# A change to a kernel

A Trainium2 kernel in raw Bass. Each change is traced through the code before it is run; then its result is given, and at the end why.

## The inputs

The reference program's inputs, by name, type and shape:

~~~text
L0_attn_a_x: float32 [4, 2048, 256]
L0_attn_a_Wq: float32 [256, 256]
L0_attn_a_Wk: float32 [256, 256]
L0_attn_a_Wv: float32 [256, 256]
L0_attn_a_Wo: float32 [256, 256]
L0_attn_b_Wq: float32 [256, 256]
L0_attn_b_bq: float32 [256]
L0_attn_b_Wk: float32 [256, 256]
L0_attn_b_bk: float32 [256]
L0_attn_b_Wv: float32 [256, 256]
L0_attn_b_bv: float32 [256]
L0_ffn_W_r: float32 [256, 256]
L0_ffn_W_k: float32 [256, 256]
L0_ffn_W_v: float32 [256, 256]
L0_ffn_mu_r: float32 [256]
L0_ffn_mu_k: float32 [256]
~~~

## The kernel

This version passes the check below. Parts that the changes do not touch are left out, as marked.

~~~python
from contextlib import ExitStack
import concourse.bass as bass
from concourse import mybir
F32 = mybir.dt.float32
BF16 = mybir.dt.bfloat16
ALU = mybir.AluOpType
ACT = mybir.ActivationFunctionType
AX = mybir.AxisListType
P = 128
B, T, C = 4, 2048, 256
H, D = 16, 16
CH = C // P
NK = 4
TC = T // NK
NJ = TC // P
G = 4
HG = H // G
VW = 32
# ... lines 19 to 24 stand in the diff
NPROD = len(Q_PART) * D
POS_STEP = 256
NPOS = T // POS_STEP * 3 + 3
FULL_ROWS = NPROD + NPOS + 3
BAND_ROWS = NPROD + 3
def start_at_one(eng, *semaphores):
    for s in semaphores:
        eng.sem_inc(s, 1)
def over_batches(eng, body):
    with eng.Fori(0, B - 1) as b:
        body(b, False)
    body(B - 1, True)
def project(nc, stage, consts, x, wq, wk, wv, bias, qk_parts, v_rows):
    with ExitStack() as ctx:
        def sb(name, shape, dt=F32):
            return ctx.enter_context(nc.sbuf_tensor(f"{stage}_{name}", shape, dt))
        def sem(name):
            return ctx.enter_context(nc.semaphore(f"{stage}_{name}"))
        def psum(name, shape):
# ... lines 44 to 53 left out
        held = sb("held", [P, 1])
# ... lines 55 to 131 left out
        def _(pool):
# ... lines 133 to 143 left out
            def norm(c, k):
                pool.wait_ge(aggr_done, c + 1)
                pool.tensor_tensor(vareps[:, k % 2], meanvar[:, k % 2, :, 1], eps[:], ALU.add).then_inc(vareps_done, 1)
# ... lines 147 to 169 left out
        def _(dve):
# ... lines 171 to 176 left out
            def norm(c, k, turn):
# ... lines 178 to 181 left out
                dve.memset(held[:], 0.0)
# ... lines 183 to 186 left out
                if not (isinstance(c, int) and c == 0):
# ... lines 188 to 195 left out
            def body(b, last):
                for k in range(NK):
# ... lines 198 to 200 left out
                    for i in range(4):
                        dve.wait_ge(qk_ready, 4 * c + i + 1)
                        dve.wait_ge(low_done, 1 + 4 * c)
                        dve.tensor_scalar(full[:, i], pQK[:, i], qk_bias[:, i // 2, i % 2:i % 2 + 1],
                                          0.25 if i < 2 else 1.0, ALU.add, ALU.mult).then_inc(full_done, 1)
                    for n in range(2):
# ... lines 207 to 209 left out
                        for j in range(2):
                            op = dve.tensor_tensor(
                                vst[:, k % 2, 2 * n + j, :, 0:D], pV[:, n, j].rearrange("p (h d) -> p h d", d=D),
                                v_bias[:].rearrange("p (h d) -> p h d", d=D), ALU.add)
                        op.then_inc(v_done, 1)
            over_batches(dve, body)
        @block.scalar
        def _(act):
            def copy_T(c, k):
                for h in range(CH):
                    act.wait_ge(xT_ready, 1 + 2 * c + h + 1)
                    if h == 0 and not (isinstance(c, int) and c == 0):
                        act.wait_ge(v_ready, 1 + 2 * (c - 1))
                    act.activation(xnT[:, k % 2, h], pT[:, h], ACT.Copy).then_inc(xnT_done, 1)
            copy_T(0, 0)
            def body(b, last):
                for k in range(NK):
                    c = b * NK + k
                    def high(i):
                        act.wait_ge(full_done, 1 + 4 * c + i + 1)
                        act.wait_ge(qk_stored[i], 1 + 16 * c)
                        act.activation(parts[:, i, 0], full[:, i], ACT.Copy).then_inc(high_done, 1)
                    def mid(i):
# ... lines 233 to 244 stand in the diff
            start_at_one(pe, xT_ready, v_ready)
            pe.wait_ge(w_loaded, 16 * n_w)
            def transpose(c, k):
                pe.wait_ge(xn_done, c + 1)
                pe.wait_ge(xnT_done, 2 * c)
                for h in range(CH):
                    for j in range(NJ):
                        last = pe.transpose(pT[:, h, j * P:(j + 1) * P], xn[:, k % 2, j, h * P:(h + 1) * P], ident[:])
                    last.then_inc(xT_ready, 1)
            transpose(0, 0)
            def body(b, last):
                for k in range(NK):
                    c = b * NK + k
                    pe.wait_ge(xnT_done, 2 * c + 2)
                    pe.wait_ge(full_done, 1 + 4 * c)
                    for i in range(4):
                        for h in range(CH):
                            mm = pe.matmul(pQK[:, i], w_sb[i // 2][:, h, i % 2 * P:(i % 2 + 1) * P],
                                           xnT[:, k % 2, h], start=(h == 0), stop=(h == CH - 1))
                        mm.then_inc(qk_ready, 1)
# ... lines 265 to 267 left out
                    for n in range(2):
                        for j in range(2):
                            t = 2 * n + j
                            for h in range(CH):
                                mm = pe.matmul(pV[:, n, j], xnT[:, k % 2, h, t * P:(t + 1) * P],
                                               w_sb[2][:, h], start=(h == 0), stop=(h == CH - 1))
                        mm.then_inc(v_ready, 1)
            over_batches(pe, body)
UNIT = [(q, t) for q in range(NK) for t in range(NJ * (q + 1))]
UNITS = len(UNIT)
CHUNK_ENDS = [NJ * (q + 1) * (q + 2) // 2 - 1 for q in range(NK)]
def unit_width(u):
    q, t = UNIT[u]
    return TC - max(0, t * P - q * TC)
def piece_width(i):
    h, t, s = PIECES[i]
    return min(TC, (t + 1) * P - s * TC)
def alternate(order):
    half = len(order) // 2
    return [i for pair in zip(order[half:][::-1], order[:half]) for i in pair]
def shares(unit_costs, piece_costs, by):
    whole, total, seen, done, out = sum(unit_costs[:by]), sum(piece_costs), 0, 0, []
    for u, cost in enumerate(unit_costs):
        seen += cost
        while done < len(piece_costs) and (sum(piece_costs[:done + 1]) <= total * seen / whole or u >= by - 1):
            done += 1
# ... lines 294 to 302 stand in the diff
def aux_count(n, q, flipped):
    return AUX * n + 1 + q + flipped
def attend_full(nc, stage, consts, qk_parts, v_rows, o_rows):
    with ExitStack() as ctx:
        def sb(name, shape, dt=F32):
            return ctx.enter_context(nc.sbuf_tensor(f"{stage}_{name}", shape, dt))
        def sem(name):
            return ctx.enter_context(nc.semaphore(f"{stage}_{name}"))
        def psum(name, shape):
            return ctx.enter_context(nc.psum_tensor(f"{stage}_{name}", shape, F32))
        q_op = [sb(f"q_op{g}", [FULL_ROWS, HG, T], BF16) for g in range(G)]
        k_op = [sb(f"k_op{g}", [FULL_ROWS, HG, T], BF16) for g in range(G)]
        v_sb = [sb(f"v_sb{i}", [P, TILES, HG, VW]) for i in range(2)]
        probs = sb("probs", [P, 2, HG, TC])
        ident = sb("ident", [P, P])
        identb = sb("identb", [P, P], BF16)
        mask_q = sb("mask_q", [P, P], BF16)
        mask_k = sb("mask_k", [P, P], BF16)
        maxes = sb("maxes", [P, HG, TILES, NK])
        negmax = sb("negmax", [P, P])
        max_rest = sb("max_rest", [HG * TILES, 2, P])
        max_parts = sb("max_parts", [HG * TILES, 3, P], BF16)
# ... lines 325 to 327 left out
        pS = psum("pS", [P, 2, 2, TC])
        pM = psum("pM", [P, 2, TC])
        pO = psum("pO", [P, TC])
        pX = psum("pX", [P, NJ, HG, VW])
        c_loaded = sem("c_loaded")
        qk_loaded = [sem(f"qk_loaded{g}") for g in range(G)]
        v_loaded = [sem(f"v_loaded{i}") for i in range(2)]
        max_loaded = sem("max_loaded")
        maxes_set = sem("maxes_set")
        s_ready = sem("s_ready")
        p_ready = sem("p_ready")
        p_used = sem("p_used")
        m_ready = sem("m_ready")
        m_used = sem("m_used")
        negmax_done = sem("negmax_done")
        split_step = sem("split_step")
        o_copied = sem("o_copied")
        aux_ready = sem("aux_ready")
        aux_free = sem("aux_free")
# ... lines 347 to 352 stand in the diff
            start_at_one(sp, o_stored)
            def load_qk(b, g):
                heads = slice(g * HG * D, (g + 1) * HG * D)
                for s in range(6):
                    for n, (dst, part) in enumerate(((q_op, Q_PART), (k_op, K_PART))):
                        sp.dma_start(dst[g][s * D:(s + 1) * D], qk_parts[n, b, part[s], heads].rearrange(
                            "(h d) t -> d h t", d=D)).then_inc(qk_loaded[g], 16)
                sp.dma_start(q_op[g][NPROD:NPROD + NPOS], consts["slopes"][g * HG:(g + 1) * HG].rearrange(
                    "h r t -> r h t")).then_inc(qk_loaded[g], 16)
            def load_v(b, g):
                sp.dma_start(v_sb[g % 2][:].rearrange("p t h d -> p t (h d)"),
                             v_rows[b, W:W + T, g * HG:(g + 1) * HG].rearrange("(t p) h d -> p t (h d)", p=P)
                             ).then_inc(v_loaded[g % 2], 16)
            for dst, name in ((ident, "ident"), (identb, "identb"), (mask_q, "mask_q"),
                              (mask_k, "mask_k")):
                sp.dma_start(dst[:], consts[name]).then_inc(c_loaded, 16)
            for g in range(G):
                for half in range(2):
                    sp.dma_start(k_op[g][NPROD:FULL_ROWS, 2 * half:2 * half + 2], consts["positions"].rearrange(
                        "r (a t) -> r a t", a=1).to_broadcast([NPOS + 3, 2, T])).then_inc(c_loaded, 16)
# ... lines 373 to 378 left out
            def store_max(n, g):
                sp.wait_ge(split_step, 4 * n + 4)
                for s in range(3):
                    row = FULL_ROWS - 3 + s
                    sp.dma_start(q_op[g][row:row + 1].rearrange("r h (t q) -> r (h t) q", q=P),
                                 max_parts[:, s]).then_inc(max_loaded, 16)
            store_max(0, 0)
            def body(b, last):
                for g in range(G):
                    n = b * G + g
                    for q in range(NK):
                        flipped = q == NK - 1 and not (last and g == G - 1)
                        if flipped:
                            store_max(n + 1, (g + 1) % G)
                        sp.wait_ge(aux_free, aux_count(n, q, flipped) + 1)
                        store_heads(sp, o_rows, o_norm, o_stored, b, g, q)
                    sp.wait_ge(p_used, UNITS * (n + 1) + 2)
                    if not last:
                        load_qk(b + 1, g)
                    if not (last and g >= 2):
                        load_v(b + (g + 2) // G, (g + 2) % G)
            over_batches(sp, body)
            sp.wait_ge(o_stored, 1 + 16 * B * G * NK)
# ... lines 402 to 423 stand in the diff
                pe.transpose(flat(pX)[:, 0:P], negmax[:], ident[:]).then_inc(aux_ready, 1)
            def turn_sums(n, q, flipped):
                pe.wait_ge(o_copied, 1 + NK * n + q + 1)
                pe.wait_ge(aux_free, aux_count(n, q, flipped))
                for j in range(NJ):
                    mm = pe.transpose(flat(pX)[:, j * P:(j + 1) * P], o_sb[:, j * P:(j + 1) * P], ident[:])
                mm.then_inc(aux_ready, 1)
            def scores(n, g, u, pair):
                q, t = UNIT[u]
                lo = max(0, t * P - q * TC)
                pe.wait_ge(p_ready, 2 * (UNITS * n + u) + pair + 1)
                for a in range(2):
                    h = 2 * pair + a
                    diag = t * P >= q * TC
                    mm = pe.matmul(pS[:, pair, a, lo:TC], k_op[g][:, h, t * P:(t + 1) * P],
                                   q_op[g][:, h, q * TC + lo:(q + 1) * TC], start=True, stop=not diag)
                    if diag:
                        mm = pe.matmul(pS[:, pair, a, lo:lo + P], identb[:], mask_k[:], start=False, stop=True)
                mm.then_inc(s_ready, 1)
            def values(n, g, u):
                q, t = UNIT[u]
                lo = max(0, t * P - q * TC)
                pe.wait_ge(p_ready, 2 * (UNITS * n + u + 1) + 2)
                if t == 0:
                    pe.wait_ge(o_copied, 1 + NK * n + q)
                for h in range(HG):
                    mm = pe.matmul(pO[VW * h:VW * (h + 1), lo:TC], v_sb[g % 2][:, t, h], probs[:, u % 2, h, lo:TC],
                                   start=(t == 0), stop=(u in CHUNK_ENDS))
# ... lines 452 to 458 stand in the diff
                    g, u = divmod(at, UNITS)
                    n = b * G + g
                    ahead = not (last and g == G - 1)
                    todo = []
                    if g < G:
                        if u == 0:
                            pe.wait_ge(max_loaded, 48 * (n + 1))
                            pe.wait_ge(v_loaded[g % 2], 16 * (b * 2 + g // 2 + 1))
                            if ahead:
                                pe.wait_ge(qk_loaded[(g + 1) % G], 16 * N_QK * (b + (g + 1) // G + 1))
                        todo = list(unit_pieces(u, PIECES_BY)) if ahead else []
                        cuts = [round(len(todo) * f) for f in (0, 0.2, 0.6)]
                        scores(n, g, u, 0)
                        for i in todo[cuts[0]:cuts[1]]:
                            piece(n + 1, (g + 1) % G, i)
                        scores(n, g, u, 1)
                        for i in todo[cuts[1]:cuts[2]]:
                            piece(n + 1, (g + 1) % G, i)
                        todo = todo[cuts[2]:]
                    if 1 <= at <= G * UNITS:
                        past, v = divmod(at - 1, UNITS)
                        values(b * G + past, past, v)
                    for i in todo:
                        piece(n + 1, (g + 1) % G, i)
                    if at >= 2 and (at - 2) % UNITS in CHUNK_ENDS:
                        past, v = divmod(at - 2, UNITS)
                        q = CHUNK_ENDS.index(v)
                        turn_sums(b * G + past, q, q == NK - 1 and not (last and past == G - 1))
                    if ahead and g < G and u == FLIP_AT:
                        flip_maxima(n + 1, aux_count(n, NK - 1, 0))
            over_batches(pe, body)
        @block.scalar
        def _(act):
            act.sem_inc(p_ready, 2)
            def body(b, last):
                for g in range(G):
                    n = b * G + g
                    for u in range(UNITS):
                        q, t = UNIT[u]
                        lo = max(0, t * P - q * TC)
                        act.wait_ge(p_used, UNITS * n + u + 1)
                        for pair in range(2):
                            act.wait_ge(s_ready, 2 * (UNITS * n + u) + pair + 1)
                            act.activation(probs[:, u % 2, 2 * pair:2 * pair + 2, lo:TC], pS[:, pair, :, lo:TC],
                                           ACT.Exp).then_inc(p_ready, 1)
            over_batches(act, body)
# ... lines 505 to 515 stand in the diff
                                  negate=True).then_inc(negmax_done, 1)
            def split_maxima(n, uses):
# ... lines 518 to 524 stand in the diff
                dve.wait_ge(p_used, UNITS * n + CHUNK_ENDS[q] + 1 + 2)
                dve.tensor_copy(o_sb[:], pO[:]).then_inc(o_copied, 1)
            def body(b, last):
                for at in range(G * UNITS + 2):
                    g, u = divmod(at, UNITS)
                    n = b * G + g
# ... lines 531 to 537 stand in the diff
                    if at >= 2 and (at - 2) % UNITS in CHUNK_ENDS:
                        past, v = divmod(at - 2, UNITS)
                        q = CHUNK_ENDS.index(v)
                        normalise(dve, b * G + past, q, q == NK - 1 and not (last and past == G - 1),
                                  pX, inv, o_norm, aux_ready, inv_done, o_stored, aux_free)
                    if ahead and u == MAX_AT:
                        finish_maxima(n + 1)
                    if ahead and u == FLIP_AT:
                        split_maxima(n + 1, aux_count(n, NK - 1, 0))
            over_batches(dve, body)
def flat(psum):
    return psum[:].rearrange("p j h d -> p (j h d)")
def normalise(dve, n, q, flipped, pX, inv, o_norm, aux_ready, inv_done, o_stored, aux_free):
    dve.wait_ge(aux_ready, aux_count(n, q, flipped) + 1)
    dve.reciprocal(inv[:], pX[:, :, :, D:D + 1]).then_inc(inv_done, 1)
    dve.wait_ge(inv_done, NK * n + q + 1)
    dve.wait_ge(o_stored, 1 + 16 * (NK * n + q))
    dve.tensor_tensor(o_norm[:], pX[:, :, :, 0:D], inv[:].to_broadcast([P, NJ, HG, D]), ALU.mult
                      ).then_inc(aux_free, 1)
def store_heads(sp, o_rows, o_norm, o_stored, b, g, q):
    sp.dma_start(o_rows[b, q * TC:(q + 1) * TC, g * HG * D:(g + 1) * HG * D].rearrange("(j p) c -> p j c", p=P),
                 o_norm[:].rearrange("p j h d -> p j (h d)")).then_inc(o_stored, 16)
def split_rows(dve, n, uses, pX, max_parts, max_rest, aux_ready, aux_free, max_loaded, split_step):
    flipped = flat(pX)[0:HG * TILES, 0:P]
    dve.wait_ge(aux_ready, uses + 1)
    dve.wait_ge(max_loaded, 48 * n)
    dve.tensor_copy(max_parts[:, 0], flipped).then_inc(split_step, 1)
    dve.wait_ge(split_step, 4 * n + 1)
    dve.tensor_tensor(max_rest[:, 0], flipped, max_parts[:, 0], ALU.subtract).then_inc(aux_free, 1)
    dve.wait_ge(aux_free, uses + 1)
    dve.tensor_copy(max_parts[:, 1], max_rest[:, 0]).then_inc(split_step, 1)
    dve.wait_ge(split_step, 4 * n + 2)
    dve.tensor_tensor(max_rest[:, 1], max_rest[:, 0], max_parts[:, 1], ALU.subtract).then_inc(split_step, 1)
    dve.wait_ge(split_step, 4 * n + 3)
# ... lines 572 to 578 stand in the diff
RING = 4
def attend_band(nc, stage, consts, qk_parts, v_rows, o_rows):
    with ExitStack() as ctx:
        def sb(name, shape, dt=F32):
            return ctx.enter_context(nc.sbuf_tensor(f"{stage}_{name}", shape, dt))
        def sem(name):
            return ctx.enter_context(nc.semaphore(f"{stage}_{name}"))
        def psum(name, shape):
            return ctx.enter_context(nc.psum_tensor(f"{stage}_{name}", shape, F32))
        q_op = [sb(f"q_op{g}", [BAND_ROWS, HG, T], BF16) for g in range(G)]
        k_op = [sb(f"k_op{g}", [BAND_ROWS, HG, W + T + W], BF16) for g in range(G)]
        v_sb = [sb(f"v_sb{i}", [P, KT, HG, VW]) for i in range(2)]
# ... lines 591 to 598 stand in the diff
        max_parts = sb("max_parts", [HG * TILES, 3, P], BF16)
        o_sb = sb("o_sb", [P, TC])
        inv = sb("inv", [P, NJ, HG, 1])
        o_norm = sb("o_norm", [P, NJ, HG, D])
        pS = psum("pS", [P, 2, HG, 2 * P])
        pM = psum("pM", [P, 2, 2, 2 * P])
        pO = psum("pO", [P, TC])
        pX = psum("pX", [P, NJ, HG, VW])
        c_loaded = sem("c_loaded")
        pads_set = sem("pads_set")
        qk_loaded = [sem(f"qk_loaded{g}") for g in range(G)]
        v_loaded = [sem(f"v_loaded{i}") for i in range(2)]
        max_loaded = sem("max_loaded")
        s_ready = sem("s_ready")
        p_ready = sem("p_ready")
        o_ready = sem("o_ready")
        m_ready = sem("m_ready")
        m_used = sem("m_used")
        negmax_done = sem("negmax_done")
        split_step = sem("split_step")
        o_copied = sem("o_copied")
        aux_ready = sem("aux_ready")
        aux_free = sem("aux_free")
# ... lines 622 to 627 stand in the diff
            start_at_one(sp, o_stored)
            def load_qk(b, g):
                heads = slice(g * HG * D, (g + 1) * HG * D)
                for s in range(6):
                    sp.dma_start(q_op[g][s * D:(s + 1) * D], qk_parts[0, b, Q_PART[s], heads].rearrange(
                        "(h d) t -> d h t", d=D)).then_inc(qk_loaded[g], 16)
                    sp.dma_start(k_op[g][s * D:(s + 1) * D, :, W:W + T], qk_parts[1, b, K_PART[s], heads].rearrange(
                        "(h d) t -> d h t", d=D)).then_inc(qk_loaded[g], 16)
            def load_v(b, g):
                sp.dma_start(v_sb[g % 2][:].rearrange("p t h d -> p t (h d)"),
                             v_rows[b, :, g * HG:(g + 1) * HG].rearrange("(t p) h d -> p t (h d)", p=P)
                             ).then_inc(v_loaded[g % 2], 16)
            for dst, name in ((ident, "ident"), (identb, "identb"), (mask_q, "band_q"),
                              (mask_k, "band_k")):
                sp.dma_start(dst[:], consts[name]).then_inc(c_loaded, 16)
            for g in range(G):
                sp.dma_start(k_op[g][NPROD:BAND_ROWS, :, W:W + T], consts["positions"][NPOS:NPOS + 3].rearrange(
                    "r (a t) -> r a t", a=1).to_broadcast([3, HG, T])).then_inc(c_loaded, 16)
            load_qk(0, 0)
# ... lines 647 to 651 left out
            def store_max(n, g):
                sp.wait_ge(split_step, 4 * n + 4)
                for s in range(3):
                    row = BAND_ROWS - 3 + s
                    sp.dma_start(q_op[g][row:row + 1].rearrange("r h (t q) -> r (h t) q", q=P),
                                 max_parts[:, s]).then_inc(max_loaded, 16)
            store_max(0, 0)
            def body(b, last):
                for g in range(G):
# ... lines 661 to 664 left out
                            store_max(n + 1, (g + 1) % G)
                        sp.wait_ge(aux_free, aux_count(n, q, flipped) + 1)
                        store_heads(sp, o_rows, o_norm, o_stored, b, g, q)
                    sp.wait_ge(o_ready, 1 + TILES * (n + 1))
                    if not last:
                        load_qk(b + 1, g)
                    if not (last and g >= 2):
                        load_v(b + (g + 2) // G, (g + 2) % G)
            over_batches(sp, body)
            sp.wait_ge(o_stored, 1 + 16 * B * G * NK)
        @block.gpsimd
        def _(pool):
            pool.memset(negmax[:, HG * TILES:], 0.0)
            for g in range(G):
                pool.memset(k_op[g][:, :, 0:W], 0.0)
                last = pool.memset(k_op[g][:, :, W + T:], 0.0)
            last.then_inc(pads_set, 1)
        @block.tensor
        def _(pe):
# ... lines 684 to 699 stand in the diff
                pe.transpose(flat(pX)[:, 0:P], negmax[:], ident[:]).then_inc(aux_ready, 1)
            def turn_sums(n, q, flipped):
                pe.wait_ge(o_copied, 1 + NK * n + q + 1)
                pe.wait_ge(aux_free, aux_count(n, q, flipped))
                for j in range(NJ):
                    mm = pe.transpose(flat(pX)[:, j * P:(j + 1) * P], o_sb[:, j * P:(j + 1) * P], ident[:])
                mm.then_inc(aux_ready, 1)
            def scores(n, g, j):
                lo, hi = (P if j == 0 else 0), (P if j == KT - 1 else 2 * P)
                edge = 0 if j == 0 else 2 if j == KT - 1 else 1
                pe.wait_ge(p_ready, KT * n + j + 1)
                for h in range(HG):
                    if h % 2 == 0:
                        pe.matmul(pS[:, (g * KT + j) % 2, h:h + 2, lo:hi], identb[:], mask_k[:, edge, :, lo:hi],
                                  start=True, stop=False)
                    mm = pe.matmul(pS[:, (g * KT + j) % 2, h, lo:hi], k_op[g][:, h, j * P:(j + 1) * P],
                                   q_op[g][:, h, (j - 1) * P + lo:(j - 1) * P + hi], start=False, stop=(h % 2 == 1))
                mm.then_inc(s_ready, 1)
            def values(n, g, t):
                pe.wait_ge(p_ready, KT * n + t + 2 + 2)
                if t % NJ == 0:
                    pe.wait_ge(o_copied, 1 + NK * n + t // NJ)
                for a in range(2):
                    for h in range(HG):
                        mm = pe.matmul(pO[VW * h:VW * (h + 1), t % NJ * P:(t % NJ + 1) * P], v_sb[g % 2][:, t + a, h],
                                       probs[:, (g * KT + t + a) % RING, h, P * (1 - a):P * (2 - a)],
                                       start=(a == 0), stop=(a == 1))
# ... lines 727 to 733 stand in the diff
                    g, j = divmod(at, KT)
                    n = b * G + g
                    ahead = g < G and not (last and g == G - 1)
                    if g < G:
                        if j == 0:
                            pe.wait_ge(max_loaded, 48 * (n + 1))
                            pe.wait_ge(v_loaded[g % 2], 16 * (b * 2 + g // 2 + 1))
                            if ahead:
                                pe.wait_ge(qk_loaded[(g + 1) % G], 16 * N_QK * (b + (g + 1) // G + 1))
                        scores(n, g, j)
                    todo = list(unit_pieces(j, BAND_PIECES_BY)) if ahead else []
                    for i in todo[:1]:
                        piece(n + 1, (g + 1) % G, i)
                    if at >= 2 and (at - 2) % KT < TILES:
                        past, t = divmod(at - 2, KT)
                        values(b * G + past, past, t)
                    for i in todo[1:]:
                        piece(n + 1, (g + 1) % G, i)
                    if at >= 3 and (at - 3) % KT in BAND_ENDS:
                        past, t = divmod(at - 3, KT)
                        q = BAND_ENDS.index(t)
                        turn_sums(b * G + past, q, q == NK - 1 and not (last and past == G - 1))
                    if ahead and j == BAND_FLIP_AT:
                        flip_maxima(n + 1, aux_count(n, NK - 1, 0))
            over_batches(pe, body)
        @block.scalar
        def _(act):
            act.sem_inc(p_ready, 2)
            def body(b, last):
                for at in range(G * KT):
                    g, j = divmod(at, KT)
                    n = b * G + g
                    lo, hi = (P if j == 0 else 0), (P if j == KT - 1 else 2 * P)
                    past, t = divmod(at - RING, KT)
                    done = TILES * past + min(t, TILES - 1) + 1 if at >= RING else 0
                    act.wait_ge(o_ready, 1 + b * (G * TILES) + done)
                    act.wait_ge(s_ready, KT * n + j + 1)
                    act.activation(probs[:, at % RING, :, lo:hi], pS[:, at % 2, :, lo:hi], ACT.Exp
                                   ).then_inc(p_ready, 1)
            over_batches(act, body)
# ... lines 774 to 791 stand in the diff
                dve.wait_ge(o_ready, 1 + TILES * n + NJ * (q + 1))
                dve.tensor_copy(o_sb[:], pO[:]).then_inc(o_copied, 1)
            def body(b, last):
                for at in range(G * KT + 2):
                    g, j = divmod(at, KT)
                    n = b * G + g
# ... lines 798 to 804 stand in the diff
                    if at >= 3 and (at - 3) % KT in BAND_ENDS:
                        past, t = divmod(at - 3, KT)
                        q = BAND_ENDS.index(t)
                        normalise(dve, b * G + past, q, q == NK - 1 and not (last and past == G - 1),
                                  pX, inv, o_norm, aux_ready, inv_done, o_stored, aux_free)
                    if ahead and j == BAND_MAX_AT:
                        finish_maxima(n + 1)
                    if ahead and j == BAND_FLIP_AT:
                        split_maxima(n + 1, aux_count(n, NK - 1, 0))
            over_batches(dve, body)
def mix(nc, stage, consts, x, o_rows, wo, wr, wk, wv, mu_r, mu_k, out):
    with ExitStack() as ctx:
        def sb(name, shape, dt=F32):
            return ctx.enter_context(nc.sbuf_tensor(f"{stage}_{name}", shape, dt))
        def sem(name):
            return ctx.enter_context(nc.semaphore(f"{stage}_{name}"))
        def psum(name, shape):
            return ctx.enter_context(nc.psum_tensor(f"{stage}_{name}", shape, F32))
        wr_sb, wk_sb, wv_sb = [sb(f"w{n}_sb", [P, CH, C]) for n in "rkv"]
# ... lines 824 to 833 left out
        held = sb("held", [P, 1])
# ... lines 835 to 916 left out
        def _(pool):
# ... lines 918 to 922 left out
            def norm(c, k):
                pool.wait_ge(aggr_done, c + 1)
                pool.tensor_tensor(vareps[:, k % 2], meanvar[:, k % 2, :, 1], eps[:], ALU.add).then_inc(vareps_done, 1)
                pool.wait_ge(vareps_done, c + 1)
                pool.tensor_tensor(rstd[:, k % 2], vareps[:, k % 2], power[:], ALU.pow).then_inc(rstd_done, 1)
            def differ(c, k):
# ... lines 929 to 931 left out
                pool.tensor_tensor(xnT[:, k % 2, :, 0:1], before, zero[:], ALU.add).then_inc(edge_done, 1)
# ... lines 933 to 938 left out
            def body(b, last):
                for k in range(NK):
# ... lines 941 to 949 left out
                    for n in range(2):
                        pool.wait_ge(prod_done, 1 + 2 * c + n + 1)
                        pool.tensor_tensor(x2[:, k % 2, 2 * n:2 * n + 2], x1[:, k, 2 * n:2 * n + 2], prod[:, n],
                                           ALU.add).then_inc(x2_done, 1)
            over_batches(pool, body)
        @block.vector
        def _(dve):
            start_at_one(dve, blend_done, prod_done)
            def residual(c, k, loads):
                dve.wait_ge(x_loaded[k % 2], 32 * loads)
                for n in range(2):
# ... lines 961 to 963 left out
                    if n == 0 and not (isinstance(c, int) and c < 3):
                        dve.wait_ge(x2_done, 1 + 2 * (c - 2))
                    op = dve.tensor_tensor(x1[:, k % NK, tiles], xt[:, k % 2, tiles],
                                           ot[:, k % 2, tiles] if wo is None else pA[:, n], ALU.add)
# ... lines 968 to 973 left out
                dve.memset(held[:], 0.0)
# ... lines 975 to 977 left out
            def normal(c, k):
                dve.wait_ge(rstd_done, c + 1)
                if not (isinstance(c, int) and c < 2):
# ... lines 981 to 985 left out
            def blend(c, k):
                dve.wait_ge(step_done, c + 1)
                for n, (dst, used) in enumerate(((xk, k_ready), (xr, r_ready))):
                    if not (isinstance(c, int) and c == 0):
                        dve.wait_ge(used, 1 + 2 * (c - 1))
                    for h in range(CH):
                        op = dve.scalar_tensor_tensor(
                            out=dst[:, k % 2, h], in0=step[:, h], scalar=mu[:, n, h:h + 1],
                            in1=xnT[:, k % 2, h, 0:TC], op0=ALU.mult, op1=ALU.add)
# ... lines 995 to 1052 left out
        def _(pe):
            start_at_one(pe, k_ready, r_ready, mv_ready)
            pe.wait_ge(w_loaded, 16 * N_W)
            def turn_heads(c, k, loads):
# ... lines 1057 to 1060 left out
                for h in range(CH):
                    for j in range(NJ):
                        mm = pe.transpose(pA[:, h].rearrange("p a c -> p (a c)")[:, j * P:(j + 1) * P],
                                          ot[:, k % 2, j, h * P:(h + 1) * P], ident[:])
                    mm.then_inc(oT_ready, 1)
            def project_heads(c):
# ... lines 1067 to 1069 left out
                for n in range(2):
                    for a in range(2):
                        t = 2 * n + a
                        for h in range(CH):
                            mm = pe.matmul(pA[:, n, a], oT[:, h, t * P:(t + 1) * P], wo_sb[:, h],
                                           start=(h == 0), stop=(h == CH - 1))
                    mm.then_inc(a_ready, 1)
            def transpose(c, k):
                pe.wait_ge(xn_done, c + 1)
                pe.wait_ge(xnT_done, 2 * c)
                for h in range(CH):
                    for j in range(NJ):
                        mm = pe.transpose(pT[:, h, j * P:(j + 1) * P], xn[:, k % 2, j, h * P:(h + 1) * P], ident[:])
                    mm.then_inc(xT_ready, 1)
            def rows_by(weights, lhs, dst, ready):
                for n in range(2):
                    for a in range(2):
                        t = 2 * n + a
                        for h in range(CH):
                            mm = pe.matmul(dst[:, n, a], lhs[:, h, t * P:(t + 1) * P], weights[:, h],
                                           start=(h == 0), stop=(h == CH - 1))
                    mm.then_inc(ready, 1)
# ... lines 1092 to 1095 left out
            def body(b, last):
                for k in range(NK):
# ... lines 1098 to 1102 left out
                    for m in range(CH):
                        for h in range(CH):
                            mm = pe.matmul(pKV[:, m].rearrange("p a c -> p (a c)"), wk_sb[:, h, m * P:(m + 1) * P],
                                           xk[:, k % 2, h], start=(h == 0), stop=(h == CH - 1))
                        mm.then_inc(k_ready, 1)
# ... lines 1108 to 1133 left out
def constants():
    import numpy as np
    bf16 = mybir.dt.np(BF16)
    def three_parts(a):
        parts = []
        for _ in range(3):
            parts.append(a.astype(bf16))
            a = a - parts[-1].astype(np.float32)
        return parts
    p = np.arange(P)
    eye = np.eye(P, dtype=np.float32)
    slope = three_parts(np.array([2.0 ** (-8.0 * h / H) for h in range(1, H + 1)], np.float32))
    pos = np.arange(T)
    slopes = np.zeros((H, NPOS, T), bf16)
    positions = np.ones((NPOS + 3, T), bf16)
    for s in range(T // POS_STEP):
        for i in range(3):
            slopes[:, 3 * s + i, s * POS_STEP:(s + 1) * POS_STEP] = slope[i][:, None]
            positions[3 * s + i] = (pos // P * P - s * POS_STEP).astype(bf16)
    for i in range(3):
        slopes[:, NPOS - 3 + i] = slope[i][:, None]
        positions[NPOS - 3 + i] = (pos % P).astype(bf16)
    def masked(valid):
        return np.where(valid, 0.0, NEG).astype(bf16)
    c = np.arange(2 * P)
    band = (c[None, :] >= p[:, None]) & (c[None, :] - p[:, None] <= P)
    left, right = c[None, :] >= W, c[None, :] < 3 * W
    lower, upper = p[:, None] >= W, p[:, None] < W
    band_q = np.stack([masked(np.stack(v, 1)) for v in ((band & left, band), (band, band), (band, band & right))], 1)
    band_k = np.stack([masked(np.stack(v, 1)) for v in ((band & lower,) * 2, (band,) * 2, (band & upper,) * 2)], 1)
# ... lines 1164 to 1170 stand in the diff
def kernel(**inputs):
    import numpy as _np
    import concourse.bacc as _bacc
    from concourse import mybir as _mybir
    from concourse.bass_utils import run_bass_kernel_spmd as _run
    nc = _bacc.Bacc("TRN2", target_bir_lowering=False, num_devices=1)
    arrays = {}
    def given(name, a):
        arrays[name] = _np.ascontiguousarray(a)
        return nc.dram_tensor(name, a.shape, _mybir.dt.from_np(a.dtype), kind="ExternalInput").ap()
    ins = {n: given(f"in_{n}", _np.asarray(a).T if n in _TRANSPOSED else _np.asarray(a)) for n, a in inputs.items()}
    consts = {n: given(f"const_{n}", a) for n, a in constants().items()}
    out = nc.dram_tensor("out_x", (B, T, C), F32, kind="ExternalOutput").ap()
    build(nc, ins, consts, out)
    r = _run(nc, [arrays], core_ids=[0])
    return r.results[0]["out_x"]
~~~

## The check

Each version is built for the chip and then run in the instruction-level simulator with its race detector on. The run must end, and the outputs must be finite and agree with the reference within bounds. A version can fail by a data race, a semaphore race, a deadlock, NaN or inf, wrong values, a read of memory that it has not written, or a refusal by the build. The simulator fills memory that was never written with NaN and refuses most reads of bytes that still belong to an earlier tile.

## Change 1, to the kernel above

~~~diff
--- before.py
+++ after.py
@@ -19,6 +19,7 @@
 TILES = T // P
 W = 64
 EPS = 1e-5
+LOWEST = -3e38
 NEG = -1e30
 Q_PART = [0, 0, 1, 1, 0, 2]
 K_PART = [0, 1, 0, 1, 2, 0]
@@ -233,12 +234,14 @@
                         act.wait_ge(rest_done, 4 * c + i + 1)
                         act.activation(parts[:, i, 1], rest[:, i], ACT.Copy).then_inc(mid_done, 1)
                     high(0)
-                    for i in range(1, 4):
-                        high(i)
-                        mid(i - 1)
-                    mid(3)
+                    high(1)
+                    mid(0)
+                    high(2)
+                    high(3)
                     if not (last and k == NK - 1):
                         copy_T(c + 1, k + 1)
+                    for i in range(1, 4):
+                        mid(i)
             over_batches(act, body)
         @block.tensor
         def _(pe):
@@ -294,9 +297,10 @@
         out.append(done)
     return out
 PIECES = alternate([(h, t, s) for t in range(TILES) for s in range(t // NJ + 1) for h in range(HG)])
-MAX_AT = UNITS - 4
+MAX_AT = UNITS - 6
 FLIP_AT = MAX_AT + 1
 PIECES_BY = shares([unit_width(u) for u in range(UNITS)], [piece_width(i) + 60 for i in range(len(PIECES))], MAX_AT)
+LEAD_BANKS = 6
 AUX = NK + 1
 def unit_pieces(u, by):
     return range(by[u - 1] if u else 0, by[u])
@@ -347,6 +351,9 @@
         inv_done = sem("inv_done")
         o_stored = sem("o_stored")
         N_C, N_QK = 4 + 2 * G, 13
+        def lead_bank(i):
+            i = i % LEAD_BANKS
+            return pM[:, i] if i < 2 else pS[:, i // 2 - 1, i % 2]
         block = ctx.enter_context(nc.Block())
         @block.sync
         def _(sp):
@@ -402,22 +409,23 @@
         @block.gpsimd
         def _(pool):
             pool.memset(negmax[:, HG * TILES:], 0.0)
-            pool.memset(maxes[:], -3e38).then_inc(maxes_set, 1)
+            pool.memset(maxes[:], LOWEST).then_inc(maxes_set, 1)
         @block.tensor
         def _(pe):
             pe.sem_inc(p_used, 2)
             pe.wait_ge(c_loaded, 16 * N_C)
-            def piece(n, g, i):
+            def piece_into(bank, g, i):
                 h, t, s = PIECES[i]
-                w = min(TC, (t + 1) * P - s * TC)
-                if not (isinstance(n, int) and n == 0 and i < 2):
-                    pe.wait_ge(m_used, len(PIECES) * n + i - 1)
+                w = piece_width(i)
                 diag = s == t // NJ
-                mm = pe.matmul(pM[:, i % 2, 0:w], q_op[g][0:FULL_ROWS - 3, h, t * P:(t + 1) * P],
+                mm = pe.matmul(bank[:, 0:w], q_op[g][0:FULL_ROWS - 3, h, t * P:(t + 1) * P],
                                k_op[g][0:FULL_ROWS - 3, h, s * TC:s * TC + w], start=True, stop=not diag)
                 if diag:
-                    mm = pe.matmul(pM[:, i % 2, w - P:w], identb[:], mask_q[:], start=False, stop=True)
+                    mm = pe.matmul(bank[:, w - P:w], identb[:], mask_q[:], start=False, stop=True)
                 mm.then_inc(m_ready, 1)
+            def piece(n, g, i):
+                pe.wait_ge(m_used, len(PIECES) * n + i - 1)
+                piece_into(pM[:, i % 2], g, i)
             def flip_maxima(n, uses):
                 pe.wait_ge(negmax_done, n + 1)
                 pe.wait_ge(aux_free, uses)
@@ -452,7 +460,9 @@
                 mm.then_inc(p_used, 1)
             pe.wait_ge(qk_loaded[0], 16 * N_QK)
             for i in range(len(PIECES)):
-                piece(0, 0, i)
+                if i >= LEAD_BANKS:
+                    pe.wait_ge(m_used, i - LEAD_BANKS + 1)
+                piece_into(lead_bank(i), 0, i)
             flip_maxima(0, 0)
             def body(b, last):
                 for at in range(G * UNITS + 2):
@@ -505,11 +515,10 @@
         @block.vector
         def _(dve):
             start_at_one(dve, o_copied)
-            def piece(n, i):
+            def piece(n, i, bank):
                 h, t, s = PIECES[i]
-                w = min(TC, (t + 1) * P - s * TC)
                 dve.wait_ge(m_ready, len(PIECES) * n + i + 1)
-                dve.reduce_max(maxes[:, h, t, s:s + 1], pM[:, i % 2, 0:w], AX.X).then_inc(m_used, 1)
+                dve.reduce_max(maxes[:, h, t, s:s + 1], bank[:, 0:piece_width(i)], AX.X).then_inc(m_used, 1)
             def finish_maxima(n):
                 dve.wait_ge(m_used, len(PIECES) * (n + 1))
                 dve.tensor_reduce(negmax[:, 0:HG * TILES], maxes[:].rearrange("p h t s -> p (h t) s"), AX.X, ALU.max,
@@ -518,7 +527,7 @@
                 split_rows(dve, n, uses, pX, max_parts, max_rest, aux_ready, aux_free, max_loaded, split_step)
             dve.wait_ge(maxes_set, 1)
             for i in range(len(PIECES)):
-                piece(0, i)
+                piece(0, i, lead_bank(i))
             finish_maxima(0)
             split_maxima(0, 0)
             def copy_sums(n, q):
@@ -531,7 +540,7 @@
                     ahead = g < G and not (last and g == G - 1)
                     if ahead:
                         for i in unit_pieces(u, PIECES_BY):
-                            piece(n + 1, i)
+                            piece(n + 1, i, pM[:, i % 2])
                     if at >= 1 and (at - 1) % UNITS in CHUNK_ENDS:
                         past, v = divmod(at - 1, UNITS)
                         copy_sums(b * G + past, CHUNK_ENDS.index(v))
@@ -572,7 +581,7 @@
     dve.tensor_copy(max_parts[:, 2], max_rest[:, 1]).then_inc(split_step, 1)
 KT = TILES + 1
 BAND_PIECES = [(h, t) for t in range(0, TILES, 2) for h in range(HG)]
-BAND_MAX_AT = KT - 3
+BAND_MAX_AT = KT - 5
 BAND_FLIP_AT = BAND_MAX_AT + 1
 BAND_PIECES_BY = shares([1] * KT, [1] * len(BAND_PIECES), BAND_MAX_AT)
 BAND_ENDS = [NJ * (q + 1) - 1 for q in range(NK)]
@@ -591,8 +600,10 @@
         probs = sb("probs", [P, RING, HG, 2 * P])
         ident = sb("ident", [P, P])
         identb = sb("identb", [P, P], BF16)
-        mask_q = sb("mask_q", [P, 3, 2, 2 * P], BF16)
+        mask_q = sb("mask_q", [P, 3, 2, 2 * P])
         mask_k = sb("mask_k", [P, 3, 2, 2 * P], BF16)
+        held = sb("held", [P, LEAD_BANKS])
+        masked = sb("masked", [P, LEAD_BANKS, 2, 2 * P], BF16)
         maxes = sb("maxes", [P, HG, TILES])
         negmax = sb("negmax", [P, P])
         max_rest = sb("max_rest", [HG * TILES, 2, P])
@@ -622,6 +633,9 @@
         inv_done = sem("inv_done")
         o_stored = sem("o_stored")
         N_C, N_QK = 4 + G, 12
+        def lead_bank(i):
+            i = i % LEAD_BANKS
+            return pM[:, i] if i < 2 else pS[:, i // 2 - 1, i % 2 * 2:i % 2 * 2 + 2]
         block = ctx.enter_context(nc.Block())
         @block.sync
         def _(sp):
@@ -684,16 +698,15 @@
             start_at_one(pe, o_ready)
             pe.wait_ge(c_loaded, 16 * N_C)
             pe.wait_ge(pads_set, 1)
+            def piece_into(bank, g, i):
+                h, t = BAND_PIECES[i]
+                for a in range(2):
+                    mm = pe.matmul(bank[:, a], q_op[g][0:NPROD, h, (t + a) * P:(t + a + 1) * P],
+                                   k_op[g][0:NPROD, h, (t + a) * P:(t + a + 2) * P], start=(a == 0), stop=(a == 1))
+                mm.then_inc(m_ready, 1)
             def piece(n, g, i):
-                h, t = BAND_PIECES[i]
-                if not (isinstance(n, int) and n == 0 and i < 2):
-                    pe.wait_ge(m_used, len(BAND_PIECES) * n + i - 1)
-                edge = 0 if t == 0 else 2 if t == TILES - 2 else 1
-                pe.matmul(pM[:, i % 2], identb[:], mask_q[:, edge], start=True, stop=False)
-                for a in range(2):
-                    mm = pe.matmul(pM[:, i % 2, a], q_op[g][0:NPROD, h, (t + a) * P:(t + a + 1) * P],
-                                   k_op[g][0:NPROD, h, (t + a) * P:(t + a + 2) * P], start=False, stop=(a == 1))
-                mm.then_inc(m_ready, 1)
+                pe.wait_ge(m_used, len(BAND_PIECES) * n + i - 1)
+                piece_into(pM[:, i % 2], g, i)
             def flip_maxima(n, uses):
                 pe.wait_ge(negmax_done, n + 1)
                 pe.wait_ge(aux_free, uses)
@@ -727,7 +740,9 @@
                 mm.then_inc(o_ready, 1)
             pe.wait_ge(qk_loaded[0], 16 * N_QK)
             for i in range(len(BAND_PIECES)):
-                piece(0, 0, i)
+                if i >= LEAD_BANKS:
+                    pe.wait_ge(m_used, i - LEAD_BANKS + 1)
+                piece_into(lead_bank(i), 0, i)
             flip_maxima(0, 0)
             def body(b, last):
                 for at in range(G * KT + 2):
@@ -774,18 +789,24 @@
         @block.vector
         def _(dve):
             start_at_one(dve, o_copied)
-            def piece(n, i):
+            def piece(n, i, bank):
                 h, t = BAND_PIECES[i]
+                edge = 0 if t == 0 else 2 if t == TILES - 2 else 1
                 dve.wait_ge(m_ready, len(BAND_PIECES) * n + i + 1)
-                dve.reduce_max(maxes[:, h, t:t + 2], pM[:, i % 2], AX.X).then_inc(m_used, 1)
+                dve.memset(held[:, i % LEAD_BANKS:i % LEAD_BANKS + 1], 0.0)
+                for a in range(2):
+                    op = dve.tensor_tensor_reduce(masked[:, i % LEAD_BANKS, a], bank[:, a], mask_q[:, edge, a], 1.0, LOWEST,
+                                                  ALU.add, ALU.max, accum_out=maxes[:, h, t + a:t + a + 1])
+                op.then_inc(m_used, 1)
             def finish_maxima(n):
                 dve.wait_ge(m_used, len(BAND_PIECES) * (n + 1))
                 dve.tensor_scalar(negmax[:, 0:HG * TILES], maxes[:].rearrange("p h t -> p (h t)"), -1.0, None, ALU.mult
                                   ).then_inc(negmax_done, 1)
             def split_maxima(n, uses):
                 split_rows(dve, n, uses, pX, max_parts, max_rest, aux_ready, aux_free, max_loaded, split_step)
+            dve.wait_ge(c_loaded, 16 * N_C)
             for i in range(len(BAND_PIECES)):
-                piece(0, i)
+                piece(0, i, lead_bank(i))
             finish_maxima(0)
             split_maxima(0, 0)
             def copy_sums(n, q):
@@ -798,7 +819,7 @@
                     ahead = g < G and not (last and g == G - 1)
                     if ahead:
                         for i in unit_pieces(j, BAND_PIECES_BY):
-                            piece(n + 1, i)
+                            piece(n + 1, i, pM[:, i % 2])
                     if at >= 2 and (at - 2) % KT in BAND_ENDS:
                         past, t = divmod(at - 2, KT)
                         copy_sums(b * G + past, BAND_ENDS.index(t))
@@ -1164,7 +1185,7 @@
     return {
         "ident": eye, "identb": eye.astype(bf16),
         "mask_q": masked(p[None, :] <= p[:, None]), "mask_k": masked(p[None, :] >= p[:, None]),
-        "slopes": slopes, "positions": positions, "band_q": band_q, "band_k": band_k,
+        "slopes": slopes, "positions": positions, "band_q": band_q.astype(np.float32), "band_k": band_k,
     }
 _TRANSPOSED = {"L0_attn_a_Wq", "L0_attn_a_Wk", "L0_attn_a_Wv", "L0_attn_a_Wo", "L0_ffn_W_r", "L0_ffn_W_k",
                "L0_ffn_W_v"}
~~~

### Trace

1. Inventory, in diff order.
- `LOWEST = -3e38` is a new constant.
- `project`, Activation queue: the order of `high`, `mid` and `copy_T` changes. It touches `parts`, `xnT`, `high_done`, `mid_done`, `xnT_done`.
- Full attention: `MAX_AT` goes from UNITS-4 to UNITS-6; `LEAD_BANKS = 6`; `lead_bank` spreads the lead pieces over pM (2 banks) and pS (4 banks). PE and DVE pieces take a bank; `m_used` waits change.
- Band: `BAND_MAX_AT` goes from KT-3 to KT-5. `mask_q` becomes fp32, and `held` and `masked` are new. The mask matmul is removed; `tensor_tensor_reduce` on DVE adds the mask. DVE gains a `c_loaded` wait.
- `band_q` is handed over as float32.

2. Project reorder. The Activation order is now high0, high1, mid0, high2, high3, copy_T, mid1, mid2, mid3. Could copy_T wait on something that needs mid1? It waits on `xT_ready` for c+1 and on `v_ready >= 1 + 2*((c+1)-1)`, which is 1+2c. PE's `transpose` needs `xn_done` and `xnT_done`, and its QK matmuls need `xnT_done` and `full_done`; none is a mid count. `high` waits on `full_done` and `qk_stored[i] >= 1 + 16*c`, the previous chunk's store. The producers of `rest_done` and the store order are left out, so this place stays open at those lines. The printed waits show no cycle.

3. Full lead pieces. PIECES has 4·4·(1+2+3+4) = 160 entries. Banks: i=0,1 use pM; i=2..5 use pS[0,0], pS[0,1], pS[1,0], pS[1,1]; i=6 returns to pM[0] after `pe.wait_ge(m_used, i - LEAD_BANKS + 1)`, that is ≥1, piece 0 read. Last trip: i=159 waits for 154, piece 153 done, bank 3. The count is exact.
Does `scores(0, ...)` overwrite an unread pS? `flip_maxima(0, 0)` waits for `negmax_done >= 1`, behind DVE's `m_used >= 160`. The pS reads are over by then.

4. Steady full pieces. piece(1,0) waits for m_used ≥ 159; pM[0] was last used by i=156. Fine.

5. Full flip position. UNITS = 4+8+12+16 = 40, CHUNK_ENDS = [3, 11, 23, 39], MAX_AT = 34, FLIP_AT = 35. `shares` puts all pieces in units 0..33, so finish at 34 finds them issued. The flip waits for `aux_free >= aux_count(n, 3, 0)` = 5n+4. PE issues turn_sums for q=0,1,2 at units 5, 13, 25, and q=3 two units after 39. Flip at 35 sits between q=2 and q=3, which its count assumes.

6. Band lead and accumulation bits. `lead_bank` gives `[P, 2, 256]` fp32, 2 KiB, one bank. `start=(a == 0)` clears the bits of that whole bank over all four quadrants (the Trainium skill's PSUM page gives this zero region); the a=1 matmul finds clear bits in its columns and overwrites. So removing the mask matmul leaves no stale sum.

7. Band DVE operands. `bank[:, a]` is the only PSUM input; `mask_q[:, edge, a]` is fp32 `[P, 256]`, matching the fp32 `band_q`. `masked` is written to SBUF as bf16. Is mask_q loaded? `dve.wait_ge(c_loaded, 16 * N_C)` asks for 128; four constant DMAs and four position DMAs give 8·16 = 128. Every maxes column is written, t and t+1 for even t. `held` and `masked` rotate over 6 slots: reuse at i=6 comes after m_ready ≥ 7, and PE issued that piece only after m_used ≥ 1. In steady state i=0 of n=1 requires m_used ≥ 31, covering i=30, the last user of slot 0.

8. Band space. q_op 65536 + k_op 69632 + v_sb 17408 + probs 16384 = 168960 bytes; the rest, with masked 6144 and mask_q 6144, brings about 190800. That is far below 208 KiB.

9. Band flip position. KT = 17, BAND_ENDS = [3, 7, 11, 15], BAND_MAX_AT = 12, BAND_FLIP_AT = 13. Is flip still after q=2's turn? PE calls `turn_sums` when `at >= 3 and (at - 3) % KT in BAND_ENDS`: at g=0 this is at = 6 (q=0), 10 (q=1), 14 (q=2). The flip is at j = 13, one trip before q=2. Previously it was at 15, one trip after.

10. Counts at n=0. `split_rows` in the lead increments `aux_free` to 1. turn_sums q=0 needs 1, normalise makes 2; q=1 needs 2, normalise makes 3. At at=13 PE runs `flip_maxima(n + 1, aux_count(n, NK - 1, 0))`, with `pe.wait_ge(aux_free, uses)` and uses = 5·0+1+3+0 = 4. `aux_free` is 3.

11. Who can supply the fourth increment? Only `normalise` for q=2 or `split_rows` for n=1. Normalise q=2 waits for `aux_ready >= aux_count(0,2,False) + 1` = 4; aux_ready is 3 (flip, q0, q1), and the fourth would come from PE's turn_sums at at=14, behind the stuck wait. Split for n=1 waits for `aux_ready >= uses + 1` = 5, also PE's. DVE itself stands at that split at j=13, before its q=2 normalise at 14. The printed initial increments touch o_stored, o_ready, o_copied and p_ready, not aux_free. PE and DVE stop for ever.

12. Does anything bypass this? `ahead` is true for g=0 in every batch, so the flip is reached on the first pass. `negmax_done >= 2` can be met, since pieces end by j=11 and finish is at 12, so the aux_free wait is indeed where PE stays.

13. Weighing. Lead banks, written bits, the mask load and the full-attention flip all close. The hole is the band flip moved ahead of the q=2 transpose while its use count still assumes q=2 came first. It occurs on every schedule. Forecast: the run should hang in the band stage, with PE on aux_free and DVE on aux_ready.

Verdict before the run: it deadlocks (chance of passing: 3 in 100).

### Result

The version deadlocked.

~~~text
DeadlockException: Deadlock detected!
simulate(): machine quiescent with 20 timeline(s) still parked — deadlock:
  Core 0: DVE waits for PE, PE waits for DVE.
  The program has branches, so an instruction said to be still to come may never run.
  Core 0: DVE is stuck at I-27903 (RegisterAlu, just before kernel.py:573): band_aux_ready (Sem218) is 3 and must be >= 5. PE I-23447 (Matmult, kernel.py:718) adds 1 on each pass of its loop, and PE is stuck in that
~~~

## Trying a fix

Steps 9 to 11 found it: DVE's message, `band_aux_ready` 3 against 5, is step 11's split wait; the text on PE is cut. `BAND_MAX_AT = KT - 5` moved the flip to trip 13. It must follow q=2's turn at 14; delaying only the flip keeps the earlier maxima.

~~~diff
--- before.py
+++ after.py
@@ -583,5 +583,5 @@
 BAND_PIECES = [(h, t) for t in range(0, TILES, 2) for h in range(HG)]
 BAND_MAX_AT = KT - 5
-BAND_FLIP_AT = BAND_MAX_AT + 1
+BAND_FLIP_AT = BAND_MAX_AT + 2
 BAND_PIECES_BY = shares([1] * KT, [1] * len(BAND_PIECES), BAND_MAX_AT)
 BAND_ENDS = [NJ * (q + 1) - 1 for q in range(NK)]
~~~

The flip falls on trip 14, where PE calls `turn_sums` first and DVE calls `normalise` before `split_maxima`. Normalise for q=2 raises `aux_free` to 4, so the flip can raise `aux_ready` to 5. No buffer or piece share changes, and full attention's flip at 35 already follows trip 25. The remaining risk is a later fault that the stop hid, in the steady band pieces or their accumulator outputs; it weighs little, since the lead pieces use the same code. Chance of passing: 85 in 100.

The patched version passed the check.

The pass confirms that the band flip, now called behind the q=2 turn on both engines, no longer stops them; the patched version was not run on a chip. The patch cures the fault and keeps the earlier maxima. It gives up one trip of the earlier flip. A larger mend would, in the band stage alone, make `aux_count` and the `flipped` arguments on PE, DVE and SP count the flip ahead of q=2.

## Why change 1 failed

The rule comes from the code: each engine runs its stream in order, and neither can pass its wait, so a use of `pX` must come in the place that `aux_count` gives it. Before the change the old constant kept the flip behind the q=2 use; the `aux_free` wait demands that order but cannot bring it about when the flip is called first. A chip running these streams would hang too (not run).

The trace in hindsight. The forecast was right. Steps 9, 10 and 11 decided it, and they hold. Step 2 rested partly on left-out lines around `rest_done` and the stores. The patched version keeps that reorder, the lead banks and the `tensor_tensor_reduce`, so its pass settles those doubts for the check, though not for a chip.

To carry over. When a constant moves one use of a shared buffer to another trip, list every use of that buffer trip by trip on each engine. Check that the order still matches the fixed use count in each wait, down to the order of calls within one trip.
